# A change to a kernel

A Trainium2 kernel in Tile. Each change is traced through the code before it is run; then its result is given, and at the end why.

## The kernel

This version passes the check below.

~~~python
import math
from contextlib import ExitStack
import concourse.bass as bass
import concourse.tile as tile
from concourse import mybir
from concourse.masks import make_identity
from concourse._compat import with_exitstack
F32 = mybir.dt.float32
AF = mybir.ActivationFunctionType
ALU = mybir.AluOpType
AX = mybir.AxisListType
PSUM = bass.MemoryType.PSUM
P = 128
EPS = 1e-5
@with_exitstack
def tile_perceiver_layer(
    ctx: ExitStack,
    tc: tile.TileContext,
    x: bass.AP,
    context: bass.AP,
    wqT: bass.AP,
    bq: bass.AP,
    wk: bass.AP,
    bk: bass.AP,
    wvT: bass.AP,
    bv: bass.AP,
    woT: bass.AP,
    bo: bass.AP,
    wlT: bass.AP,
    wrT: bass.AP,
    att_l: bass.AP,
    att_r: bass.AP,
    wfT: bass.AP,
    ln_gamma: bass.AP,
    ln_beta: bass.AP,
    router_wT: bass.AP,
    router_b: bass.AP,
    w1: bass.AP,
    b1: bass.AP,
    w2: bass.AP,
    b2: bass.AP,
    out: bass.AP,
):
    nc = tc.nc
    B, T, D = x.shape
    S = context.shape[1]
    NT = B * T
    NTT = NT // P
    ND = D // P
    H = 8
    HD = D // H
    E = b2.shape[0]
    NP1 = w1.shape[1]
    NP2 = w2.shape[1]
    SB = 512
    NSB = -(-S // SB)
    SCALE = 1.0 / math.sqrt(D / 16)
    xf = x.flatten_outer_dims()
    outf = out.flatten_outer_dims()
    const = ctx.enter_context(tc.tile_pool(name="const", bufs=1))
    stream = ctx.enter_context(tc.tile_pool(name="stream", bufs=2))
    small = ctx.enter_context(tc.tile_pool(name="small", bufs=4))
    work = ctx.enter_context(tc.tile_pool(name="work", bufs=2))
    ident = const.tile([P, P], F32, name="ident")
    make_identity(nc, ident)
    eps = const.tile([P, 1], F32, name="eps")
    nc.vector.memset(eps, EPS)
    xs = const.tile([P, NTT, D], F32, name="xs")
    nc.sync.dma_start(out=xs, in_=xf.rearrange("(t p) d -> p t d", p=P))
    def load_cols(src, name):
        t = const.tile([P, src.shape[1]], F32, name=name)
        nc.scalar.dma_start(out=t, in_=src)
        return t
    def load_rows(src, name):
        t = const.tile([P, src.shape[0]], F32, name=name)
        nc.scalar.dma_start(out=t, in_=src.partition_broadcast(P))
        return t
    bq_sb = load_cols(bq, "bq_sb")
    bk_sb = load_cols(bk, "bk_sb")
    bv_sb = load_cols(bv, "bv_sb")
    b1_sb = load_cols(b1, "b1_sb")
    bo_sb = load_rows(bo, "bo_sb")
    gamma_sb = load_rows(ln_gamma, "gamma_sb")
    beta_sb = load_rows(ln_beta, "beta_sb")
    attl_sb = load_rows(att_l, "attl_sb")
    attr_sb = load_rows(att_r, "attr_sb")
    rb_sb = load_rows(router_b, "rb_sb")
    b2_sb = const.tile([E, D], F32, name="b2_sb")
    nc.scalar.dma_start(out=b2_sb, in_=b2)
    rw_sb = const.tile([P, ND, E], F32, name="rw_sb")
    nc.scalar.dma_start(out=rw_sb, in_=router_wT)
    same = const.tile([P, P], F32, name="same")
    nc.gpsimd.memset(same, 0.0)
    for i in range(P // T):
        nc.gpsimd.memset(same[i * T : (i + 1) * T, i * T : (i + 1) * T], 1.0)
    stacked = const.tile([P, T], F32, name="stacked")
    nc.vector.tensor_tensor(stacked, ident[:, 0:T], ident[:, T : 2 * T], ALU.add)
    before = const.tile([P, E, E], F32, name="before")
    nc.gpsimd.memset(before, 0.0)
    for e in range(1, E):
        nc.gpsimd.memset(before[:, e, 0:e], 1.0)
    hT = const.tile([P, ND, NT], F32, name="hT")
    gates = const.tile([P, NTT, E], F32, name="gates")
    def layernorm(dst, src):
        stats = small.tile([P, 6], F32, tag="stats", name="stats")
        mv = small.tile([P, 2], F32, tag="mv", name="mv")
        rstd = small.tile([P, 1], F32, tag="rstd", name="rstd")
        nc.vector.bn_stats(out=stats, in_=src)
        nc.vector.bn_aggr(out=mv, in_=stats)
        nc.scalar.activation(rstd, mv[:, 1:2], AF.Sqrt, bias=eps)
        nc.vector.reciprocal(rstd, rstd)
        nc.vector.tensor_scalar(dst, src, mv[:, 0:1], rstd, ALU.subtract, ALU.mult)
    with ExitStack() as attn:
        wpool = attn.enter_context(tc.tile_pool(name="wpool", bufs=3))
        ps = attn.enter_context(tc.tile_pool(name="ps", bufs=2, space=PSUM))
        def load_weight(src, eng):
            t = wpool.tile([P, ND, D], F32, tag="w", name="w")
            eng.dma_start(out=t, in_=src.rearrange("(k p) e -> p k e", p=P))
            return t
        def transpose_tile(dst, src, t):
            tr = ps.tile([P, ND, P], F32, tag="tr", name="tr")
            for k in range(ND):
                nc.tensor.transpose(tr[:, k, :], src[:, k * P : (k + 1) * P], ident)
            nc.vector.tensor_copy(dst[:, :, t * P : (t + 1) * P], tr)
        def project_T(dst, w, src, bias):
            for m in range(ND):
                mm = ps.tile([P, NT], F32, tag="mm", name="mm", bufs=3)
                for k in range(ND):
                    nc.tensor.matmul(
                        mm,
                        w[:, k, m * P : (m + 1) * P],
                        src[:, k, :],
                        start=(k == 0),
                        stop=(k == ND - 1),
                    )
                if bias is None:
                    nc.vector.tensor_copy(dst[:, m, :], mm)
                else:
                    nc.scalar.activation(
                        dst[:, m, :], mm, AF.Identity, bias=bias[:, m : m + 1]
                    )
        def project(w, src, t):
            mm = ps.tile([P, D], F32, tag="mm", name="mm", bufs=3)
            for k in range(ND):
                nc.tensor.matmul(
                    mm,
                    src[:, k, t * P : (t + 1) * P],
                    w[:, k, :],
                    start=(k == 0),
                    stop=(k == ND - 1),
                )
            return mm
        with ExitStack() as cross:
            cpool = cross.enter_context(tc.tile_pool(name="cpool", bufs=8))
            tpool = cross.enter_context(tc.tile_pool(name="tpool", bufs=2))
            one = cross.enter_context(tc.tile_pool(name="one", bufs=1))
            wq_sb = load_weight(wqT, nc.sync)
            wk_sb = load_weight(wk, nc.sync)
            wv_sb = load_weight(wvT, nc.gpsimd)
            wo_sb = load_weight(woT, nc.gpsimd)
            for t in range(NTT):
                xn = work.tile([P, D], F32, tag="xn", name="xn")
                layernorm(xn, xs[:, t, :])
                transpose_tile(hT, xn, t)
            qT = one.tile([P, ND, NT], F32, tag="qT", name="qT")
            project_T(qT, wq_sb, hT, bq_sb)
            qkT = one.tile([P, ND, NT], F32, tag="qkT", name="qkT")
            project_T(qkT, wk_sb, qT, None)
            qb = one.tile([P, NTT], F32, tag="qb", name="qb")
            qb_ps = ps.tile([P, NTT], F32, tag="sc", name="qb_ps")
            for t in range(NTT):
                for k in range(ND):
                    nc.tensor.matmul(
                        qb_ps[:, t : t + 1],
                        qT[:, k, t * P : (t + 1) * P],
                        bk_sb[:, k : k + 1],
                        start=(k == 0),
                        stop=(k == ND - 1),
                    )
            nc.vector.tensor_scalar(qb, qb_ps, SCALE, None, ALU.mult)
            for t in range(NTT):
                cs = {}
                for j in range(NSB):
                    n = min(SB, S - j * SB)
                    for i in range(2):
                        src = context[2 * t + i, j * SB : j * SB + n, :]
                        if n == SB:
                            c = cpool.tile([P, SB // P, D], F32, tag="c", name="c")
                            nc.sync.dma_start(
                                out=c, in_=src.rearrange("(c p) d -> p c d", p=P)
                            )
                        else:
                            assert n <= P
                            c = cpool.tile([P, 1, D], F32, tag="cl", name="cl", bufs=3)
                            nc.sync.dma_start(out=c[:n, 0, :], in_=src)
                        cs[j, i] = c
                sc = one.tile([P, S], F32, tag="sc", name="sc")
                mx = small.tile([P, NSB], F32, tag="mx", name="mx")
                for j in range(NSB):
                    n = min(SB, S - j * SB)
                    cT = []
                    for i in range(2):
                        ct = tpool.tile([P, ND, SB], F32, tag="cT", name="cT")
                        for k in range(ND):
                            tr = ps.tile([P, SB], F32, tag="tr", name="tr")
                            for c in range(-(-n // P)):
                                w = min(P, n - c * P)
                                nc.tensor.transpose(
                                    tr[:, c * P : c * P + w],
                                    cs[j, i][:w, c, k * P : (k + 1) * P],
                                    ident[:w, :w],
                                )
                            if k % 2:
                                nc.scalar.copy(ct[:, k, :n], tr[:, :n])
                            else:
                                nc.vector.tensor_copy(ct[:, k, :n], tr[:, :n])
                        cT.append(ct)
                    sc_ps = ps.tile([P, SB], F32, tag="sc", name="sc_ps")
                    for k in range(ND):
                        for i in range(2):
                            r = t * P + i * T
                            nc.tensor.matmul(
                                sc_ps[i * T : (i + 1) * T, :n],
                                qkT[:, k, r : r + T],
                                cT[i][:, k, :n],
                                start=(k == 0),
                                stop=(k == ND - 1),
                            )
                    blk = sc[:, j * SB : j * SB + n]
                    nc.scalar.activation(
                        blk, sc_ps[:, :n], AF.Identity, bias=qb[:, t : t + 1], scale=SCALE
                    )
                    nc.vector.tensor_reduce(mx[:, j : j + 1], blk, AX.X, ALU.max)
                nmax = small.tile([P, 1], F32, tag="nmax", name="nmax")
                nc.vector.tensor_reduce(nmax, mx, AX.X, ALU.max, negate=True)
                ssum = small.tile([P, 1], F32, tag="ssum", name="ssum")
                nc.scalar.activation(sc, sc, AF.Exp, bias=nmax, accum_out=ssum)
                rsum = small.tile([P, 1], F32, tag="rsum", name="rsum")
                nc.vector.reciprocal(rsum, ssum)
                av = ps.tile([P, D], F32, tag="mm", name="av", bufs=3)
                for j in range(NSB):
                    n = min(SB, S - j * SB)
                    nch = -(-n // P)
                    tr = ps.tile([P, SB // P, P], F32, tag="tr", name="tr")
                    for c in range(nch):
                        w = min(P, n - c * P)
                        s0 = j * SB + c * P
                        nc.tensor.transpose(tr[:w, c, :], sc[:, s0 : s0 + w], ident)
                    pT = tpool.tile([P, SB // P, P], F32, tag="pT", name="pT")
                    w = min(P, n)
                    nc.vector.tensor_copy(pT[:w, :nch, :], tr[:w, :nch, :])
                    for c in range(nch):
                        for i in range(2):
                            nc.tensor.matmul(
                                av[i * T : (i + 1) * T, :],
                                pT[:w, c, i * T : (i + 1) * T],
                                cs[j, i][:w, c, :],
                                start=(j == 0 and c == 0),
                                stop=(j == NSB - 1 and c == nch - 1),
                            )
                avg = work.tile([P, D], F32, tag="xn", name="avg")
                nc.vector.tensor_scalar(avg, av, rsum, None, ALU.mult)
                transpose_tile(hT, avg, t)
            vT = one.tile([P, ND, NT], F32, tag="qT", name="vT")
            project_T(vT, wv_sb, hT, bv_sb)
            for t in range(NTT):
                mm = project(wo_sb, vT, t)
                nc.gpsimd.tensor_tensor(xs[:, t, :], xs[:, t, :], bo_sb, ALU.add)
                nc.vector.tensor_tensor(xs[:, t, :], mm, xs[:, t, :], ALU.add)
        with ExitStack() as selfa:
            one = selfa.enter_context(tc.tile_pool(name="selfone", bufs=1))
            wide = selfa.enter_context(tc.tile_pool(name="wide", bufs=2))
            probs = [one.tile([P, H, P], F32, tag=f"probs{i}", name=f"probs{i}") for i in range(2)]
            for pr in probs:
                nc.gpsimd.memset(pr, 0.0)
            wl_sb = load_weight(wlT, nc.gpsimd)
            wr_sb = load_weight(wrT, nc.gpsimd)
            wf_sb = load_weight(wfT, nc.gpsimd)
            hs = one.tile([P, NTT, D], F32, tag="hs", name="hs")
            for t in range(NTT):
                layernorm(hs[:, t, :], xs[:, t, :])
                transpose_tile(hT, hs[:, t, :], t)
            def half_score(dst, f, att):
                lk = wide.tile([P, H, HD], F32, tag="lk", name="lk")
                nc.vector.scalar_tensor_tensor(lk, f, 0.01, f, ALU.mult, ALU.max)
                nc.vector.tensor_tensor(
                    lk, lk, att.unsqueeze(1).to_broadcast([P, H, HD]), ALU.mult
                )
                nc.vector.tensor_reduce(dst, lk, AX.X, ALU.add)
            def per_head(a):
                return a.unsqueeze(2).to_broadcast([a.shape[0], H, T])
            for t in range(NTT):
                fl = wide.tile([P, H, HD], F32, tag="fl", name="fl")
                fr = wide.tile([P, H, HD], F32, tag="fr", name="fr")
                nc.scalar.copy(fl.rearrange("p h d -> p (h d)"), project(wl_sb, hT, t))
                nc.scalar.copy(fr.rearrange("p h d -> p (h d)"), project(wr_sb, hT, t))
                sl = small.tile([P, H], F32, tag="sl", name="sl")
                sr = small.tile([P, H], F32, tag="sr", name="sr")
                half_score(sl, fl, attl_sb)
                half_score(sr, fr, attr_sb)
                dg = wide.tile([P, H, T], F32, tag="dg", name="dg")
                nc.vector.tensor_tensor(
                    dg,
                    stacked.unsqueeze(1).to_broadcast([P, H, T]),
                    per_head(sr),
                    ALU.mult,
                )
                srb = ps.tile([P, H, T], F32, tag="sc", name="srb")
                nc.tensor.matmul(srb, same, dg, start=True, stop=True)
                score = wide.tile([P, H, T], F32, tag="score", name="score")
                nc.vector.tensor_tensor(score, srb, per_head(sl), ALU.add)
                mx = small.tile([P, H], F32, tag="mxh", name="mxh")
                nc.vector.tensor_reduce(mx, score, AX.X, ALU.max)
                nc.vector.tensor_tensor(score, score, per_head(mx), ALU.subtract)
                nc.scalar.activation(score, score, AF.Exp)
                ssum = small.tile([P, H], F32, tag="sumh", name="sumh")
                nc.vector.tensor_reduce(ssum, score, AX.X, ALU.add)
                nc.vector.reciprocal(ssum, ssum)
                pr = probs[t % 2]
                for i in range(P // T):
                    r = slice(i * T, (i + 1) * T)
                    nc.vector.tensor_tensor(
                        pr[r, :, i * T : (i + 1) * T],
                        score[r],
                        per_head(ssum[r, :]),
                        ALU.mult,
                    )
                prT = wide.tile([P, H, P], F32, tag="prT", name="prT")
                for g in range(2):
                    tr = ps.tile([P, H // 2, P], F32, tag="tr", name="tr")
                    for c in range(H // 2):
                        nc.tensor.transpose(tr[:, c, :], pr[:, g * (H // 2) + c, :], ident)
                    nc.scalar.copy(prT[:, g * (H // 2) : (g + 1) * (H // 2), :], tr)
                sa_ps = ps.tile([P, ND, P], F32, tag="mm", name="sa_ps", bufs=3)
                for h in range(H):
                    r = (h % 2) * HD
                    nc.tensor.matmul(
                        sa_ps[r : r + HD, h // 2, :],
                        fr[:, h, :],
                        prT[:, h, :],
                        start=True,
                        stop=True,
                    )
                saT = wide.tile([P, ND, P], F32, tag="saT", name="saT")
                nc.scalar.copy(saT, sa_ps)
                y = wide.tile([P, D], F32, tag="y", name="y")
                nc.vector.tensor_tensor(y, project(wf_sb, saT, 0), hs[:, t, :], ALU.add)
                layernorm(y, y)
                nc.gpsimd.tensor_tensor(y, y, gamma_sb, ALU.mult)
                nc.gpsimd.tensor_tensor(y, y, beta_sb, ALU.add)
                nc.vector.tensor_tensor(xs[:, t, :], xs[:, t, :], y, ALU.add)
            for t in range(NTT):
                xn = work.tile([P, D], F32, tag="xn", name="xn")
                layernorm(xn, xs[:, t, :])
                transpose_tile(hT, xn, t)
            lg_ps = ps.tile([P, NTT, E], F32, tag="sc", name="lg_ps")
            for t in range(NTT):
                for k in range(ND):
                    nc.tensor.matmul(
                        lg_ps[:, t, :],
                        hT[:, k, t * P : (t + 1) * P],
                        rw_sb[:, k, :],
                        start=(k == 0),
                        stop=(k == ND - 1),
                    )
            lg = one.tile([P, NTT, E], F32, tag="lg", name="lg")
            nc.vector.tensor_tensor(
                lg, lg_ps, rb_sb.unsqueeze(1).to_broadcast([P, NTT, E]), ALU.add
            )
            rank = one.tile([P, NTT, E], F32, tag="rank", name="rank")
            full = [P, NTT, E, E]
            above = one.tile(full, F32, tag="above", name="above")
            equal = one.tile(full, F32, tag="equal", name="equal")
            other = lg.unsqueeze(2).to_broadcast(full)
            mine = lg.unsqueeze(3).to_broadcast(full)
            nc.vector.tensor_tensor(above, other, mine, ALU.is_gt)
            nc.vector.tensor_tensor(equal, other, mine, ALU.is_equal)
            nc.vector.tensor_tensor(
                equal, equal, before.unsqueeze(1).to_broadcast(full), ALU.mult
            )
            nc.vector.tensor_tensor(above, above, equal, ALU.add)
            nc.vector.tensor_reduce(rank, above, AX.X, ALU.add)
            top = one.tile([P, NTT], F32, tag="top", name="top")
            nc.vector.tensor_reduce(top, lg, AX.X, ALU.max)
            nc.vector.tensor_tensor(
                lg, lg, top.unsqueeze(2).to_broadcast([P, NTT, E]), ALU.subtract
            )
            nc.scalar.activation(lg, lg, AF.Exp)
            nc.vector.scalar_tensor_tensor(lg, rank, 1.5, lg, ALU.is_lt, ALU.mult)
            nc.vector.tensor_reduce(top, lg, AX.X, ALU.add)
            nc.vector.reciprocal(top, top)
            nc.vector.tensor_tensor(
                gates, lg, top.unsqueeze(2).to_broadcast([P, NTT, E]), ALU.mult
            )
            tr = ps.tile([P, NT], F32, tag="tr", name="tr")
            for t in range(NTT):
                nc.tensor.transpose(tr[:E, t * P : (t + 1) * P], gates[:, t, :], ident)
            gatesT = one.tile([E, NT], F32, tag="gatesT", name="gatesT")
            nc.vector.tensor_copy(gatesT, tr[:E, :])
            for t in range(NTT):
                mm = ps.tile([P, D], F32, tag="mm", name="mm", bufs=3)
                nc.tensor.matmul(
                    mm, gatesT[:, t * P : (t + 1) * P], b2_sb, start=True, stop=True
                )
                nc.vector.tensor_tensor(xs[:, t, :], mm, xs[:, t, :], ALU.add)
    with ExitStack() as ffn:
        gpool = ffn.enter_context(tc.tile_pool(name="gpool", bufs=12))
        hps = ffn.enter_context(tc.tile_pool(name="hps", bufs=2, space=PSUM))
        ops = ffn.enter_context(tc.tile_pool(name="ops", bufs=1, space=PSUM))
        PC = w1.shape[4] // (2 * ND * P)
        NC1 = NP1 * PC
        NC2 = NC1 // NP2
        for e in range(E):
            gs = []
            for i in range(NP1):
                w1_sb = stream.tile([P, ND, 2, PC * P], F32, tag="w1", name="w1_sb")
                nc.sync.dma_start(out=w1_sb.rearrange("p a b c -> p (a b c)"), in_=w1[e, i, :, 0, :])
                g = gpool.tile([P, PC, NT], F32, tag="g", name="g")
                for c in range(PC):
                    hp = []
                    for half in range(2):
                        h = hps.tile([P, NT], F32, tag=f"h{half}", name=f"h{half}")
                        for k in range(ND):
                            nc.tensor.matmul(
                                h,
                                w1_sb[:, k, half, c * P : (c + 1) * P],
                                hT[:, k, :],
                                start=(k == 0),
                                stop=(k == ND - 1),
                            )
                        hp.append(h)
                    col = e * 2 * NC1 + i * PC + c
                    nc.scalar.activation(
                        g[:, c, :], hp[0], AF.Silu, bias=b1_sb[:, col : col + 1]
                    )
                    nc.vector.scalar_tensor_tensor(
                        g[:, c, :],
                        hp[1],
                        b1_sb[:, col + NC1 : col + NC1 + 1],
                        g[:, c, :],
                        ALU.add,
                        ALU.mult,
                    )
                gs.append(g)
            os = [ops.tile([P, D], F32, tag=f"o{t}", name=f"o{t}") for t in range(NTT)]
            for i in range(NP2):
                w2_sb = stream.tile([P, NC2, D], F32, tag="w2", name="w2_sb")
                nc.sync.dma_start(out=w2_sb, in_=w2[e, i])
                for c in range(NC2):
                    n = i * NC2 + c
                    for t in range(NTT):
                        nc.tensor.matmul(
                            os[t],
                            gs[n // PC][:, n % PC, t * P : (t + 1) * P],
                            w2_sb[:, c, :],
                            start=(n == 0),
                            stop=(n == NC1 - 1),
                        )
            for t in range(NTT):
                nc.vector.scalar_tensor_tensor(
                    xs[:, t, :],
                    os[t],
                    gates[:, t, e : e + 1],
                    xs[:, t, :],
                    ALU.mult,
                    ALU.add,
                )
                if e == E - 1:
                    nc.sync.dma_start(out=outf[t * P : (t + 1) * P, :], in_=xs[:, t, :])
def _layout(v):
    import numpy as np
    a = {k: np.asarray(x) for k, x in v.items()}
    def cols(b):
        return b.reshape(-1, P).T
    w1, w2 = a["L0_ffn_w1"], a["L0_ffn_w2"]
    E, H2, D = w1.shape
    hid = H2 // 2
    w1p = w1.reshape(E, 2, hid // 256, 256, D // P, P).transpose(0, 2, 5, 4, 1, 3)
    w1p = w1p.reshape(E, hid // 256, P, 1, -1)
    w2p = w2.reshape(E, D, hid // 512, 4, P).transpose(0, 2, 4, 3, 1)
    rw = a["L0_ffn_router_w"].T.reshape(D // P, P, E).transpose(1, 0, 2)
    laid = {
        "x": a["x"],
        "context": a["ctx_1024"],
        "wqT": a["L0_xattn_Wq"].T,
        "bq": cols(a["L0_xattn_bq"]),
        "wk": a["L0_xattn_Wk"],
        "bk": cols(a["L0_xattn_bk"]),
        "wvT": a["L0_xattn_Wv"].T,
        "bv": cols(a["L0_xattn_bv"]),
        "woT": a["L0_xattn_Wo"].T,
        "bo": a["L0_xattn_bo"],
        "wlT": a["L0_attn_Wl"].T,
        "wrT": a["L0_attn_Wr"].T,
        "att_l": a["L0_attn_att_l"].reshape(-1),
        "att_r": a["L0_attn_att_r"].reshape(-1),
        "wfT": a["L0_attn_Wf"].T,
        "ln_gamma": a["L0_attn_ln_gamma"],
        "ln_beta": a["L0_attn_ln_beta"],
        "router_wT": rw,
        "router_b": a["L0_ffn_router_b"],
        "w1": w1p,
        "b1": cols(a["L0_ffn_b1"]),
        "w2": w2p,
        "b2": a["L0_ffn_b2"],
    }
    return {k: np.ascontiguousarray(x) for k, x in laid.items()}
def kernel(**inputs):
    import concourse.bacc as _bacc
    import concourse.tile as _tile
    from concourse import mybir as _mybir
    from concourse.bass_utils import run_bass_kernel_spmd as _run
    nc = _bacc.Bacc("TRN2", target_bir_lowering=False, num_devices=1)
    arrays, args = {}, []
    for name, a in _layout(inputs).items():
        arrays[f"in_{name}_dram"] = a
        args.append(
            nc.dram_tensor(
                f"in_{name}_dram", a.shape, _mybir.dt.from_np(a.dtype), kind="ExternalInput"
            ).ap()
        )
    shape = inputs["x"].shape
    args.append(nc.dram_tensor("out_0_dram", shape, F32, kind="ExternalOutput").ap())
    with _tile.TileContext(nc) as tc:
        tile_perceiver_layer(tc, *args)
    r = _run(nc, [arrays], core_ids=[0])
    return r.results[0]["out_0_dram"]
~~~

## The check

Each version is built for the chip and then run in the instruction-level simulator with its race detector on. The run must end, and the outputs must be finite and agree with the reference within bounds. A version can fail by a data race, a semaphore race, a deadlock, NaN or inf, wrong values, a read of memory that it has not written, or a refusal by the build. The simulator fills memory that was never written with NaN and refuses most reads of bytes that still belong to an earlier tile. Tile gives a tile its slot at its first write; tiles of one tag take their slots in the order in which the code first writes them, while other ready work may be reordered; a deadlock over slots is found when the kernel is built.

## Change 1, to the kernel above

~~~diff
--- before.py
+++ after.py
@@ -58,7 +58,6 @@
     xf = x.flatten_outer_dims()
     outf = out.flatten_outer_dims()
     const = ctx.enter_context(tc.tile_pool(name="const", bufs=1))
-    stream = ctx.enter_context(tc.tile_pool(name="stream", bufs=2))
     small = ctx.enter_context(tc.tile_pool(name="small", bufs=4))
     work = ctx.enter_context(tc.tile_pool(name="work", bufs=2))
     ident = const.tile([P, P], F32, name="ident")
@@ -71,17 +70,14 @@
         t = const.tile([P, src.shape[1]], F32, name=name)
         nc.scalar.dma_start(out=t, in_=src)
         return t
-    def load_rows(src, name):
-        t = const.tile([P, src.shape[0]], F32, name=name)
+    def load_rows(src, name, pool=const):
+        t = pool.tile([P, src.shape[0]], F32, name=name)
         nc.scalar.dma_start(out=t, in_=src.partition_broadcast(P))
         return t
     bq_sb = load_cols(bq, "bq_sb")
     bk_sb = load_cols(bk, "bk_sb")
     bv_sb = load_cols(bv, "bv_sb")
     b1_sb = load_cols(b1, "b1_sb")
-    bo_sb = load_rows(bo, "bo_sb")
-    gamma_sb = load_rows(ln_gamma, "gamma_sb")
-    beta_sb = load_rows(ln_beta, "beta_sb")
     attl_sb = load_rows(att_l, "attl_sb")
     attr_sb = load_rows(att_r, "attr_sb")
     rb_sb = load_rows(router_b, "rb_sb")
@@ -99,8 +95,37 @@
     nc.gpsimd.memset(before, 0.0)
     for e in range(1, E):
         nc.gpsimd.memset(before[:, e, 0:e], 1.0)
-    hT = const.tile([P, ND, NT], F32, name="hT")
-    gates = const.tile([P, NTT, E], F32, name="gates")
+    tri = const.tile([P, P], F32, name="tri")
+    nc.gpsimd.memset(tri, 1.0)
+    nc.gpsimd.affine_select(
+        out=tri, in_=tri, pattern=[[1, P]], compare_op=ALU.is_gt, fill=0.0, base=0,
+        channel_multiplier=-1,
+    )
+    ones = const.tile([P, P], F32, name="ones")
+    nc.gpsimd.memset(ones, 1.0)
+    first = const.tile([P, E], F32, name="first")
+    for e in range(E):
+        nc.gpsimd.memset(first[:, e : e + 1], float(e * NT))
+    masks = const.tile([P, NTT, E], F32, name="masks")
+    place = const.tile([P, NTT, 2], mybir.dt.int32, name="place")
+    weight = const.tile([P, NTT, 2], F32, name="weight")
+    counts = const.tile([1, E], mybir.dt.int32, name="counts")
+    dram = ctx.enter_context(tc.tile_pool(name="dram", bufs=1, space=bass.MemoryType.DRAM))
+    sorted_x = dram.tile([E * NT, D], F32, name="sorted_x")
+    sorted_y = dram.tile([E * NT, D], F32, name="sorted_y")
+    NPAN = NP1 + NP2
+    PAN = w1.shape[4]
+    EARLY, LATE = 3, 13
+    early = ctx.enter_context(tc.tile_pool(name="early", bufs=EARLY))
+    panels = {}
+    def load_panel(n, pool):
+        e, i = divmod(n, NPAN)
+        t = pool.tile([P, PAN], F32, tag="panel", name="panel")
+        src = w1[e, i, :, 0, :] if i < NP1 else w2[e, i - NP1].rearrange("p c d -> p (c d)")
+        nc.sync.dma_start(out=t, in_=src)
+        panels[n] = t
+    for n in range(EARLY):
+        load_panel(n, early)
     def layernorm(dst, src):
         stats = small.tile([P, 6], F32, tag="stats", name="stats")
         mv = small.tile([P, 2], F32, tag="mv", name="mv")
@@ -111,6 +136,12 @@
         nc.vector.reciprocal(rstd, rstd)
         nc.vector.tensor_scalar(dst, src, mv[:, 0:1], rstd, ALU.subtract, ALU.mult)
     with ExitStack() as attn:
+        wide_const = attn.enter_context(tc.tile_pool(name="wide_const", bufs=1))
+        hT = wide_const.tile([P, ND, NT], F32, name="hT")
+        xr = wide_const.tile([P, NTT, D], F32, name="xr")
+        bo_sb = load_rows(bo, "bo_sb", wide_const)
+        gamma_sb = load_rows(ln_gamma, "gamma_sb", wide_const)
+        beta_sb = load_rows(ln_beta, "beta_sb", wide_const)
         wpool = attn.enter_context(tc.tile_pool(name="wpool", bufs=3))
         ps = attn.enter_context(tc.tile_pool(name="ps", bufs=2, space=PSUM))
         def load_weight(src, eng):
@@ -151,7 +182,7 @@
                 )
             return mm
         with ExitStack() as cross:
-            cpool = cross.enter_context(tc.tile_pool(name="cpool", bufs=8))
+            cpool = cross.enter_context(tc.tile_pool(name="cpool", bufs=7))
             tpool = cross.enter_context(tc.tile_pool(name="tpool", bufs=2))
             one = cross.enter_context(tc.tile_pool(name="one", bufs=1))
             wq_sb = load_weight(wqT, nc.sync)
@@ -277,6 +308,7 @@
             wr_sb = load_weight(wrT, nc.gpsimd)
             wf_sb = load_weight(wfT, nc.gpsimd)
             hs = one.tile([P, NTT, D], F32, tag="hs", name="hs")
+            scattered = []
             for t in range(NTT):
                 layernorm(hs[:, t, :], xs[:, t, :])
                 transpose_tile(hT, hs[:, t, :], t)
@@ -349,124 +381,178 @@
                 nc.gpsimd.tensor_tensor(y, y, gamma_sb, ALU.mult)
                 nc.gpsimd.tensor_tensor(y, y, beta_sb, ALU.add)
                 nc.vector.tensor_tensor(xs[:, t, :], xs[:, t, :], y, ALU.add)
-            for t in range(NTT):
-                xn = work.tile([P, D], F32, tag="xn", name="xn")
+                xn = xr[:, t, :]
                 layernorm(xn, xs[:, t, :])
-                transpose_tile(hT, xn, t)
-            lg_ps = ps.tile([P, NTT, E], F32, tag="sc", name="lg_ps")
-            for t in range(NTT):
+                tr = ps.tile([P, ND, P], F32, tag="tr", name="tr")
+                for k in range(ND):
+                    nc.tensor.transpose(tr[:, k, :], xn[:, k * P : (k + 1) * P], ident)
+                rT = wide.tile([P, ND, P], F32, tag="rT", name="rT")
+                nc.vector.tensor_copy(rT, tr)
+                lg_ps = ps.tile([P, E], F32, tag="sc", name="lg_ps")
                 for k in range(ND):
                     nc.tensor.matmul(
-                        lg_ps[:, t, :],
-                        hT[:, k, t * P : (t + 1) * P],
-                        rw_sb[:, k, :],
-                        start=(k == 0),
-                        stop=(k == ND - 1),
-                    )
-            lg = one.tile([P, NTT, E], F32, tag="lg", name="lg")
-            nc.vector.tensor_tensor(
-                lg, lg_ps, rb_sb.unsqueeze(1).to_broadcast([P, NTT, E]), ALU.add
-            )
-            rank = one.tile([P, NTT, E], F32, tag="rank", name="rank")
-            full = [P, NTT, E, E]
-            above = one.tile(full, F32, tag="above", name="above")
-            equal = one.tile(full, F32, tag="equal", name="equal")
-            other = lg.unsqueeze(2).to_broadcast(full)
-            mine = lg.unsqueeze(3).to_broadcast(full)
-            nc.vector.tensor_tensor(above, other, mine, ALU.is_gt)
-            nc.vector.tensor_tensor(equal, other, mine, ALU.is_equal)
-            nc.vector.tensor_tensor(
-                equal, equal, before.unsqueeze(1).to_broadcast(full), ALU.mult
-            )
-            nc.vector.tensor_tensor(above, above, equal, ALU.add)
-            nc.vector.tensor_reduce(rank, above, AX.X, ALU.add)
-            top = one.tile([P, NTT], F32, tag="top", name="top")
-            nc.vector.tensor_reduce(top, lg, AX.X, ALU.max)
-            nc.vector.tensor_tensor(
-                lg, lg, top.unsqueeze(2).to_broadcast([P, NTT, E]), ALU.subtract
-            )
-            nc.scalar.activation(lg, lg, AF.Exp)
-            nc.vector.scalar_tensor_tensor(lg, rank, 1.5, lg, ALU.is_lt, ALU.mult)
-            nc.vector.tensor_reduce(top, lg, AX.X, ALU.add)
-            nc.vector.reciprocal(top, top)
-            nc.vector.tensor_tensor(
-                gates, lg, top.unsqueeze(2).to_broadcast([P, NTT, E]), ALU.mult
-            )
-            tr = ps.tile([P, NT], F32, tag="tr", name="tr")
+                        lg_ps, rT[:, k, :], rw_sb[:, k, :], start=(k == 0), stop=(k == ND - 1)
+                    )
+                lg = small.tile([P, E], F32, tag="lg", name="lg")
+                nc.vector.tensor_tensor(lg, lg_ps, rb_sb, ALU.add)
+                full = [P, E, E]
+                above = small.tile(full, F32, tag="above", name="above")
+                equal = small.tile(full, F32, tag="equal", name="equal")
+                other = lg.unsqueeze(1).to_broadcast(full)
+                mine = lg.unsqueeze(2).to_broadcast(full)
+                nc.vector.tensor_tensor(above, other, mine, ALU.is_gt)
+                nc.vector.tensor_tensor(equal, other, mine, ALU.is_equal)
+                nc.vector.tensor_tensor(equal, equal, before, ALU.mult)
+                nc.vector.tensor_tensor(above, above, equal, ALU.add)
+                rank = small.tile([P, E], F32, tag="rank", name="rank")
+                nc.vector.tensor_reduce(rank, above, AX.X, ALU.add)
+                nc.vector.tensor_scalar(masks[:, t, :], rank, 1.5, None, ALU.is_lt)
+                pos = ps.tile([P, E], F32, tag="sc", name="pos")
+                for u in range(t + 1):
+                    nc.tensor.matmul(
+                        pos, tri if u == t else ones, masks[:, u, :], start=(u == 0), stop=(u == t)
+                    )
+                picks = small.tile([P, 2, E], F32, tag="picks", name="picks")
+                nc.vector.tensor_scalar(picks[:, 0, :], rank, 0.5, None, ALU.is_lt)
+                nc.vector.tensor_scalar(picks[:, 1, :], rank, 1.0, None, ALU.is_equal)
+                top = small.tile([P, 1], F32, tag="top", name="top")
+                nc.vector.tensor_reduce(top, lg, AX.X, ALU.max, negate=True)
+                told = small.tile([P, 2, E], F32, tag="told", name="told")
+                nc.scalar.activation(told[:, 1, :], lg, AF.Exp, bias=top)
+                nc.vector.tensor_tensor(told[:, 1, :], told[:, 1, :], masks[:, t, :], ALU.mult)
+                norm = small.tile([P, 1], F32, tag="norm", name="norm")
+                nc.vector.tensor_reduce(norm, told[:, 1, :], AX.X, ALU.add)
+                nc.vector.reciprocal(norm, norm)
+                nc.vector.tensor_scalar(told[:, 1, :], told[:, 1, :], norm, None, ALU.mult)
+                nc.vector.tensor_tensor(told[:, 0, :], pos, first, ALU.add)
+                both = small.tile([P, 2, 2, E], F32, tag="both", name="both")
+                nc.vector.tensor_tensor(
+                    both,
+                    picks.unsqueeze(2).to_broadcast([P, 2, 2, E]),
+                    told.unsqueeze(1).to_broadcast([P, 2, 2, E]),
+                    ALU.mult,
+                )
+                found = small.tile([P, 2, 2], F32, tag="found", name="found")
+                nc.vector.tensor_reduce(found, both, AX.X, ALU.add)
+                nc.vector.tensor_copy(place[:, t, :], found[:, :, 0])
+                nc.vector.tensor_copy(weight[:, t, :], found[:, :, 1])
+                for c in range(2):
+                    scattered.append(
+                        nc.gpsimd.indirect_dma_start(
+                            out=sorted_x,
+                            out_offset=bass.IndirectOffsetOnAxis(ap=place[:, t, c : c + 1], axis=0),
+                            in_=xn,
+                            in_offset=None,
+                        )
+                    )
+                tg = ps.tile([E, P], F32, tag="tr", name="tg")
+                nc.tensor.transpose(tg, told[:, 1, :], ident)
+                gT = small.tile([E, P], F32, tag="gT", name="gT")
+                nc.scalar.copy(gT, tg)
+                mm = ps.tile([P, D], F32, tag="mm", name="mm", bufs=3)
+                nc.tensor.matmul(mm, gT, b2_sb, start=True, stop=True)
+                nc.vector.tensor_tensor(xs[:, t, :], mm, xs[:, t, :], ALU.add)
+            cnt = ps.tile([1, E], F32, tag="sc", name="cnt")
             for t in range(NTT):
-                nc.tensor.transpose(tr[:E, t * P : (t + 1) * P], gates[:, t, :], ident)
-            gatesT = one.tile([E, NT], F32, tag="gatesT", name="gatesT")
-            nc.vector.tensor_copy(gatesT, tr[:E, :])
-            for t in range(NTT):
-                mm = ps.tile([P, D], F32, tag="mm", name="mm", bufs=3)
                 nc.tensor.matmul(
-                    mm, gatesT[:, t * P : (t + 1) * P], b2_sb, start=True, stop=True
-                )
-                nc.vector.tensor_tensor(xs[:, t, :], mm, xs[:, t, :], ALU.add)
+                    cnt, ones[:, 0:1], masks[:, t, :], start=(t == 0), stop=(t == NTT - 1)
+                )
+            nc.vector.tensor_copy(counts, cnt)
     with ExitStack() as ffn:
-        gpool = ffn.enter_context(tc.tile_pool(name="gpool", bufs=12))
-        hps = ffn.enter_context(tc.tile_pool(name="hps", bufs=2, space=PSUM))
-        ops = ffn.enter_context(tc.tile_pool(name="ops", bufs=1, space=PSUM))
-        PC = w1.shape[4] // (2 * ND * P)
+        late = ffn.enter_context(tc.tile_pool(name="late", bufs=LATE))
+        rows = ffn.enter_context(tc.tile_pool(name="rows", bufs=2))
+        cols = ffn.enter_context(tc.tile_pool(name="cols", bufs=2))
+        gpool = ffn.enter_context(tc.tile_pool(name="gpool", bufs=2))
+        tps = ffn.enter_context(tc.tile_pool(name="tps", bufs=2, space=PSUM))
+        hps = ffn.enter_context(tc.tile_pool(name="hps", bufs=3, space=PSUM))
+        ops = ffn.enter_context(tc.tile_pool(name="ops", bufs=2, space=PSUM))
+        PC = PAN // (2 * ND * P)
         NC1 = NP1 * PC
         NC2 = NC1 // NP2
+        NB = NT // P
+        engines = [mybir.EngineType.PE, mybir.EngineType.Activation, mybir.EngineType.DVE]
+        def load_rows_of(e):
+            r = rows.tile([P, NB, D], F32, tag="r", name="r")
+            nc.scalar.dma_start(
+                out=r, in_=sorted_x[e * NT : (e + 1) * NT, :].rearrange("(j p) d -> p j d", p=P)
+            )
+            return r
+        def turn(r, j):
+            tr = tps.tile([P, ND, P], F32, tag="t", name="t")
+            for k in range(ND):
+                nc.tensor.transpose(tr[:, k, :], r[:, j, k * P : (k + 1) * P], ident)
+            xT = cols.tile([P, ND, P], F32, tag="x0" if j == 0 else "xT", name="xT")
+            nc.vector.tensor_copy(xT, tr)
+            return xT
+        def block(e, j, xT, r):
+            g = gpool.tile([P, NC1, P], F32, tag="g", name="g")
+            for n in range(NC1):
+                w = panels[e * NPAN + n // PC].rearrange(
+                    "p (k h c) -> p k h c", k=ND, h=2
+                )
+                h = hps.tile([P, 2, P], F32, tag="h", name="h")
+                for half in range(2):
+                    for k in range(ND):
+                        nc.tensor.matmul(
+                            h[:, half, :],
+                            w[:, k, half, (n % PC) * P : (n % PC + 1) * P],
+                            xT[:, k, :],
+                            start=(k == 0),
+                            stop=(k == ND - 1),
+                        )
+                col = e * 2 * NC1 + n
+                nc.scalar.activation(
+                    g[:, n, :], h[:, 0, :], AF.Silu, bias=b1_sb[:, col : col + 1]
+                )
+                nc.vector.scalar_tensor_tensor(
+                    g[:, n, :],
+                    h[:, 1, :],
+                    b1_sb[:, col + NC1 : col + NC1 + 1],
+                    g[:, n, :],
+                    ALU.add,
+                    ALU.mult,
+                )
+            ahead = turn(r, j + 1) if j + 1 < NB else None
+            o = ops.tile([P, D], F32, tag="o", name="o")
+            for n in range(NC1):
+                w = panels[e * NPAN + NP1 + n // NC2].rearrange("p (c d) -> p c d", c=NC2)
+                nc.tensor.matmul(
+                    o, g[:, n, :], w[:, n % NC2, :], start=(n == 0), stop=(n == NC1 - 1)
+                )
+            y = work.tile([P, D], F32, tag="y", name="y")
+            nc.scalar.copy(y, o)
+            nc.scalar.dma_start(out=sorted_y[e * NT + j * P : e * NT + (j + 1) * P, :], in_=y)
+            if j + 1 < NB:
+                with tc.If(held[e] > (j + 1) * P):
+                    block(e, j + 1, ahead, r)
+        held = [
+            nc.values_load(counts[0:1, e : e + 1], engines=engines, min_val=0, max_val=NT)
+            for e in range(E)
+        ]
+        asked = EARLY
+        r = load_rows_of(0)
+        xT = turn(r, 0)
         for e in range(E):
-            gs = []
-            for i in range(NP1):
-                w1_sb = stream.tile([P, ND, 2, PC * P], F32, tag="w1", name="w1_sb")
-                nc.sync.dma_start(out=w1_sb.rearrange("p a b c -> p (a b c)"), in_=w1[e, i, :, 0, :])
-                g = gpool.tile([P, PC, NT], F32, tag="g", name="g")
-                for c in range(PC):
-                    hp = []
-                    for half in range(2):
-                        h = hps.tile([P, NT], F32, tag=f"h{half}", name=f"h{half}")
-                        for k in range(ND):
-                            nc.tensor.matmul(
-                                h,
-                                w1_sb[:, k, half, c * P : (c + 1) * P],
-                                hT[:, k, :],
-                                start=(k == 0),
-                                stop=(k == ND - 1),
-                            )
-                        hp.append(h)
-                    col = e * 2 * NC1 + i * PC + c
-                    nc.scalar.activation(
-                        g[:, c, :], hp[0], AF.Silu, bias=b1_sb[:, col : col + 1]
-                    )
-                    nc.vector.scalar_tensor_tensor(
-                        g[:, c, :],
-                        hp[1],
-                        b1_sb[:, col + NC1 : col + NC1 + 1],
-                        g[:, c, :],
-                        ALU.add,
-                        ALU.mult,
-                    )
-                gs.append(g)
-            os = [ops.tile([P, D], F32, tag=f"o{t}", name=f"o{t}") for t in range(NTT)]
-            for i in range(NP2):
-                w2_sb = stream.tile([P, NC2, D], F32, tag="w2", name="w2_sb")
-                nc.sync.dma_start(out=w2_sb, in_=w2[e, i])
-                for c in range(NC2):
-                    n = i * NC2 + c
-                    for t in range(NTT):
-                        nc.tensor.matmul(
-                            os[t],
-                            gs[n // PC][:, n % PC, t * P : (t + 1) * P],
-                            w2_sb[:, c, :],
-                            start=(n == 0),
-                            stop=(n == NC1 - 1),
-                        )
-            for t in range(NTT):
+            while asked < min(E * NPAN, e * NPAN + EARLY + LATE):
+                load_panel(asked, early if asked % (EARLY + LATE) < EARLY else late)
+                asked += 1
+            r_next = load_rows_of(e + 1) if e + 1 < E else None
+            xT_next = turn(r_next, 0) if e + 1 < E else None
+            block(e, 0, xT, r)
+            r, xT = r_next, xT_next
+        for t in range(NTT):
+            for c in range(2):
+                y = rows.tile([P, D], F32, tag="back", name="back", bufs=4)
+                nc.gpsimd.indirect_dma_start(
+                    out=y,
+                    out_offset=None,
+                    in_=sorted_y,
+                    in_offset=bass.IndirectOffsetOnAxis(ap=place[:, t, c : c + 1], axis=0),
+                )
                 nc.vector.scalar_tensor_tensor(
-                    xs[:, t, :],
-                    os[t],
-                    gates[:, t, e : e + 1],
-                    xs[:, t, :],
-                    ALU.mult,
-                    ALU.add,
-                )
-                if e == E - 1:
-                    nc.sync.dma_start(out=outf[t * P : (t + 1) * P, :], in_=xs[:, t, :])
+                    xs[:, t, :], y, weight[:, t, c : c + 1], xs[:, t, :], ALU.mult, ALU.add
+                )
+            nc.sync.dma_start(out=outf[t * P : (t + 1) * P, :], in_=xs[:, t, :])
 def _layout(v):
     import numpy as np
     a = {k: np.asarray(x) for k, x in v.items()}
~~~

### Trace

1. Hunks in order.
   - Pool `stream` goes.
   - `load_rows` gains a `pool` argument. `bo_sb`, `gamma_sb`, `beta_sb`, `hT` and the new `xr` live in `wide_const`, opened inside `attn`. `gates` goes.
   - New constants: `tri`, `ones`, `first`, `masks`, `place`, `weight`, `counts`.
   - New DRAM tiles: `sorted_x` and `sorted_y`, `[E * NT, D]`.
   - New pool `early` with 3 panel slots, filled by panels 0 to 2.
   - `cpool` goes from 8 to 7 buffers.
   - Routing moves inside the self-attention tile loop, with two indirect scatters per tile into `sorted_x`.
   - The FFN is rewritten: pools `late` (13), `rows`, `cols`, `gpool`, `tps`, `hps`, `ops`; blocks of 128 rows per expert, later blocks under nested `tc.If`; a gather from `sorted_y` and a weighted add.

2. Shapes. `stacked` adds `ident[:, 0:T]` and `ident[:, T : 2 * T]`, so T = 64. The output `sa_ps[r : r + HD, h // 2, :]` over H = 8 needs ND = 4, so D = 512. The old `o{t}` banks plus four `h` banks allow NTT up to 4; NT = 512 is the working value. From `_layout`, w1's last axis is 4 * 2 * 256 = 2048, so PAN = 2048 (8 KiB) and PC = 2. A w2 panel is 4 * 512 = 2048, so one tag fits both; NC2 = 4. E and the hidden width are not printed.

3. PSUM. In `attn`, `tr` 2 + `mm` 3 + `sc` 2 = 7 banks; `pos`, `cnt`, `lg_ps` and `tg` reuse these tags. In `ffn`, 2 + 3 + 2 = 7 banks. Tile `h` holds two accumulation groups in one bank: could half 1's start spoil half 0? Half 0's four matmuls end before half 1 starts, and the Trainium skill (PSUM) says a first matmul clears bits, not data. Closed.

4. SBUF. The cross phase loses one 8 KiB `c` slot and gains 24 KiB of `early` and 8 KiB of `xr`, while the 32 KiB or so of `stream` goes. For the FFN, `late` 104, `early` 24, `rows` 16 + 8, `cols` 8, `xs` 8, `work` 8, and `gpool` about 16 if the hidden width is 2048. With small tiles this comes close to 208 KiB. The width is unseen, so the exact total cannot be formed. With 1601 context columns, three full blocks plus a tail, one t needs 6 `c` tiles, which 7 slots hold.

5. Panels. Panel n goes to `early` if n % 16 < 3, else `late`. At e = 0 the loop asks for panels 3 to 15, which fill 13 late slots. Panel 16 reuses panel 0's slot, panel 19 panel 3's. At expert e the bound is `e * NPAN + EARLY + LATE`, so the replaced panel is below `e * NPAN`, whose readers (including those under `If`) were written earlier. With NPAN = 12, expert 1 needs panels to 23 and may ask up to 27. No self-wait while NPAN is at most 16.

6. Position arithmetic. `affine_select` keeps 1 where i - p > 0, so `tri[p, i]` is 1 for p < i. As stationary operand it gives token i the count of earlier tokens in its tile; `ones` adds earlier tiles. For t = 0 only `tri`; t = 2 uses masks 0 and 1 with `ones`; t = 3 uses three. Adding `e * NT` gives unique rows. `masks[:, u, :]` is written for every u <= t first. The scatter indices are unique, as the skill (DMA) requires within one DMA.

7. Choice arithmetic. `before[:, e, 0:e]` breaks ties with lower index first, matching `mine` on axis 1 and `other` on axis 2. `picks` selects ranks 0 and 1, `told` holds position and gate, and `both` reduces to `found[:, c, what]`. Values below E * NT are exact in fp32 and convert to int32. Gates are masked and normalised before the pick. The b2 term uses `gT` from the same gates. Values agree with the old router.

8. Engines. GpSimd touches no PSUM: `tri`, memsets and indirect DMAs are SBUF or DRAM. `counts` is copied from PSUM by VectorE. The `If` bodies use PE, ACT and DVE only, with DMA stores on `nc.scalar`; `held` is loaded on those three engines. That matches.

9. Nested slots. `cols` has 2 `xT` slots, yet three `ahead` tiles are written for NB = 4: j = 1 outside the If, j = 2 in the first, j = 3 in the second. Could tile 3 wait for tile 1 for ever? Tile 1's last reader is the h matmul in block 1, written before `turn(r, 3)` in block 2. A slot is free there if the release may be placed inside the If. How a release is placed across an If is builder behaviour not printed, so this stays a possible fault only.

10. Who writes `sorted_x`? The only writers are the scatters:
   `out=sorted_x, out_offset=bass.IndirectOffsetOnAxis(ap=place[:, t, c : c + 1], axis=0)`
   Each tile t sends 128 tokens twice. Over four tiles, 2 * 512 = 1024 rows are written out of E * 512. No memset or other DMA writes the rest.

11. Who reads it?
   `in_=sorted_x[e * NT : (e + 1) * NT, :].rearrange("(j p) d -> p j d", p=P)`
   This loads all 512 rows of expert e whatever its count. Were E = 8, 4096 rows would be read and 3072 of them never written. For any E above 2 some rows are unwritten. An expert with count 100 has rows 100 to 511 of its region unwritten. The read itself is certain; it is not guarded by `held`.

12. Do unwritten rows reach compute? `turn(r, 0)` transposes rows 0 to 127 of each expert unconditionally, so an expert with fewer than 128 tokens has unwritten rows among those handed to `nc.tensor.transpose`. A last partial block does the same. `turn(r, 1)` also runs unconditionally, outside the If, in `ahead = turn(r, j + 1) if j + 1 < NB else None`. So an expert with count below 256 sends unwritten rows through TensorE and the VectorE copy to `xT`. With 1024 picks, every expert having 256 or more needs E <= 4 and exact balance; otherwise this path is met.

13. Would the results be clean anyway? If the transpose moves data, a NaN token stays in its own column of `xT`, its own column of `h` and `g`, and its own row of `o` and `y`. The gather reads only `place` rows, each written by its expert's block, since `held[e] > (j + 1) * P` covers every counted row. So the output could be finite. But the Trainium skill (TensorE) gives the transpose as `in.T @ identity`; evaluated as a product, 0 * NaN would spread to all 128 tokens. Should the load let them through, NaN appears in `xT`, Silu and `y` on the way.

14. Remaining places. The list `scattered` is built and never read. Order between scatter and load then rests on Tile's tracking of the DRAM tile, which names `sorted_x` in both; no race is shown. The gathers from `sorted_y` follow the stores by the same tracking. `y` tag `back` has 4 slots, used in turn. The final store follows both adds.

15. Ranking. Step 9 is possible and depends on unseen builder behaviour; step 4 is tight but not over by printed lines. Steps 10 to 12 are met on every schedule: padding rows of `sorted_x` are loaded without ever being written. An uninitialised-read report on the DMA is the near alternative, and a pass is possible if internal NaN that never reaches the output is tolerated. The forecast is NaN on the way, from the unwritten rows of `sorted_x`.

Verdict before the run: it produces NaN or inf (chance of passing: 30 in 100).

### Result

The version deadlocked.

~~~text
DeadlockException: Deadlock detected!
Tile xT_2999 (needed by I-2816, BassTileConditionalBlock from kernel.py::526) is waiting for a slot of tag 'xT' (without tag= or offset=, a tile's tag is its name) of pool 'cols' (bufs=2); all of that tag's slots are held by xT_2589, xT_2794.
If the tiles on a line above must be live at the same time, raise bufs= for their tag or give some of them another tag.
  line 610, in kernel: with _tile.TileContext(nc) as tc:
~~~

## Trying a fix

Step 9 found this: `xT_2589`, `xT_2794` and `xT_2999` are its tiles for j = 1, 2 and 3, and I-2816 is the inner `If`. Both holders outlive their slots' reuse there, so `xT` needs `NB - 1` slots; one fewer `back` slot pays the space.

~~~diff
--- before.py
+++ after.py
@@ -482,5 +482,11 @@
             for k in range(ND):
                 nc.tensor.transpose(tr[:, k, :], r[:, j, k * P : (k + 1) * P], ident)
-            xT = cols.tile([P, ND, P], F32, tag="x0" if j == 0 else "xT", name="xT")
+            xT = cols.tile(
+                [P, ND, P],
+                F32,
+                tag="x0" if j == 0 else "xT",
+                name="xT",
+                bufs=2 if j == 0 else NB - 1,
+            )
             nc.vector.tensor_copy(xT, tr)
             return xT
@@ -543,5 +549,5 @@
         for t in range(NTT):
             for c in range(2):
-                y = rows.tile([P, D], F32, tag="back", name="back", bufs=4)
+                y = rows.tile([P, D], F32, tag="back", name="back", bufs=3)
                 nc.gpsimd.indirect_dma_start(
                     out=y,
~~~

With NB = 4 the tag has three slots, one for each tile that an expert writes ahead, so within one expert none waits for a release across an `If`. The added slot and the dropped `back` slot are 2 KiB each, leaving the total unchanged; three `back` slots still rotate, each freed by its add. The other block tiles stay within one level. The main risk is hidden so far: unwritten `sorted_x` rows may be refused or spread NaN. Chance of passing: 57 in 100.

The patched version was refused by the build.

~~~text
ValueError: tc.If if_I-3021: instruction I-10499 in arm block tile_context_49_kernel_if_I-2611_true_if_I-2816_true_if_I-3021_false executes on engine SP, but the condition value is only available on Activation, DVE, PE — engines without the condition value skip the If's arms entirely, so this work would never execute and anything synchronizing with it would deadlock at the join. Make the condition value available on SP (e.g. values_load(..., engines=...) or alloc_registers(..., engines=...) that include it), or move this work out of the If.
  line 616, in kernel: with _tile.TileContext(nc) as tc:
~~~

### A second try, on top of the first

The slot deadlock no longer shows; another fault that it hid does. The message puts I-10499, an SP instruction, in the false arm of `if_I-3021`, the third nested `If`, while `held` is loaded on PE, Activation and DVE through `engines`. No printed line of `block` issues on SP, and that arm is empty in the code, so I-10499 is likely bookkeeping that Tile adds, perhaps for the arm's store. Step 8's list is therefore too short. The store must stay under the `If`, so SP needs the value; one list serves every nested `If`. Separately, steps 10 to 12 hold: `load_rows_of` reads E * 512 rows, of which scatters write 1024. That is a read of unwritten memory for E above 2, so `sorted_x` is zeroed from `probs` first.

~~~diff
--- before.py
+++ after.py
@@ -305,4 +305,9 @@
             for pr in probs:
                 nc.gpsimd.memset(pr, 0.0)
+            for n in range(E * NT // P):
+                nc.sync.dma_start(
+                    out=sorted_x[n * P : (n + 1) * P, :],
+                    in_=probs[n % 2].rearrange("p h q -> p (h q)")[:, 0:D],
+                )
             wl_sb = load_weight(wlT, nc.gpsimd)
             wr_sb = load_weight(wrT, nc.gpsimd)
@@ -471,5 +476,10 @@
         NC2 = NC1 // NP2
         NB = NT // P
-        engines = [mybir.EngineType.PE, mybir.EngineType.Activation, mybir.EngineType.DVE]
+        engines = [
+            mybir.EngineType.PE,
+            mybir.EngineType.Activation,
+            mybir.EngineType.DVE,
+            mybir.EngineType.SP,
+        ]
         def load_rows_of(e):
             r = rows.tile([P, NB, D], F32, tag="r", name="r")
~~~

SP then evaluates every `held` condition and takes the same arms, and its panel loads for an expert precede that expert's `If`. The fill covers all E * NT rows with zeros, and Tile's tracking should order it before the scatters. No SBUF is added. Risks are an unlisted engine in another arm, a missed order between fill and scatter on `sorted_x`, and a space or semaphore fault still hidden. Chance of passing: 60 in 100.

The patched version passed the check.

The run confirms that SP in `engines`, three `xT` slots, the `sorted_x` fill and the `back` cut together pass the check; the patched version was not run on a chip. The patch cures both faults that the messages showed. The first try called I-2816 the inner `If`; the second message shows it as the middle of three, inside I-2611 and around I-3021. That try also said that the other block tiles stay within one level, but `r` and the panels are loaded outside the `If` blocks and read inside them; neither is written inside an `If`. What I-10499 does is not shown, and the printed store is issued by `nc.scalar`, so the second try's link between the store and SP is a guess; that SP lacks the value is the message's own statement. It gives up one `back` slot, so fewer gathers may be outstanding. The need for the `sorted_x` fill is unproven.

## Why change 1 failed

The deciding rule is Tile's: an `If` is scheduled as one discrete unit, and a tile is released only after all its accessors. A tile written outside an `If` and read inside it keeps its slot until that unit ends. Before the change no `tc.If` stood in the kernel.

The second rule is in the build's own message: an engine without the condition value skips the arms entirely, so every engine with an instruction in either arm needs the value.

On a chip. The build stops while the instructions are being ordered, so no program exists and nothing reaches a chip.

The trace in hindsight. Step 9 stood at the right place. It said "A slot is free there if the release may be placed inside the If", and left it as "a possible fault only". Taking the `If` as one unit, with release after all accessors, closes that question.

Step 15 then ranked a fault met while running above one that stops the build. The build comes first, so a slot deadlock outranks NaN.

Step 8 ended with "That matches", having counted only the engines of the printed lines. The first try's run refused that list: an arm with no printed line held work for SP.

Steps 10 to 12 are sound that for E above 2 rows of `sorted_x` are read unwritten, and the last patch fills them. What the check would have reported for them was not run, since both failing versions stopped in the build. Step 12's "E <= 4 and exact balance" is loose: exact balance is forced only at E = 4. An expert with exactly 256 tokens also still sends unwritten rows 256 to 383 through `turn(r, 2)` in block 1.

To carry over. When tiles are handed into nested `tc.If` blocks, count as live together the tile about to be written and every earlier tile of its tag that was handed into an If still open, and compare that with `bufs`; the last read inside the If does not free the slot. Where the build names a further engine in an arm, load the condition value there too, or move that work out of the `If`.
